# A change to a kernel

A Trainium2 kernel in raw Bass. Each change is traced through the code before it is run; then its result is given, and at the end why.

## The inputs

From the reference program:

~~~python
kernel_name = 'mk_decoder_postln_d1_seqx_r4_7e9924'
~~~

The reference program's inputs, by name, type and shape:

~~~text
x: float32 [4, 1024, 256]
ctx_1024: float32 [4, 77, 256]
L0_attn_w_q: float32 [256, 256]
L0_attn_w_k: float32 [256, 256]
L0_attn_w_v: float32 [256, 256]
L0_attn_w_o: float32 [256, 256]
L0_xattn_Wq: float32 [256, 256]
L0_xattn_bq: float32 [256]
L0_xattn_Wk: float32 [256, 256]
L0_xattn_bk: float32 [256]
L0_xattn_Wv: float32 [256, 256]
L0_xattn_bv: float32 [256]
L0_ffn_gate_w: float32 [256, 8]
L0_ffn_gate_b: float32 [8]
L0_ffn_w1: float32 [8, 256, 1024]
L0_ffn_b1: float32 [8, 1024]
L0_ffn_w2: float32 [8, 1024, 256]
L0_ffn_b2: float32 [8, 256]
~~~

## The kernel

This version passes the check below. Parts that the changes do not touch are left out, as marked.

~~~python
from contextlib import ExitStack
import numpy as np
import concourse.bass as bass
from concourse import mybir
F32, BF16 = mybir.dt.float32, mybir.dt.bfloat16
I32, U32 = mybir.dt.int32, mybir.dt.uint32
ALU, ACT, AX = mybir.AluOpType, mybir.ActivationFunctionType, mybir.AxisListType
P = 128
B, S, D = 4, 1024, 256
C = 77
CP = 96
H, HD = 16, 16
NE, F = 8, 1024
KD = D // P
TB = S // P
NT = B * TB
FT = F // P
NH = B * H
EPS = 1e-5
BETA = D ** -0.5
Q_PARTS = "hhhmml"
K_PARTS = "hmlhmh"
STACK = 16 * len(Q_PARTS)
FULL = STACK + 3
ROWS_E = B * S + P
FFN_TILES = 2 * NT + NE - 1
SPARE = FFN_TILES - 2 * NT
# ... lines 28 to 33 stand in the diff
    def __init__(self, sem, per=0, by=1, credit=0):
        self.sem, self.per, self.by, self.credit = sem, per, by, credit
    def value(self, it, k):
        return it * (self.per * self.by) + (k + self.credit) * self.by
    def wait(self, eng, it, k):
        v = self.value(it, k)
        if isinstance(v, int) and v <= 0:
            return
        eng.wait_ge(self.sem, v)
def settle(eng, sem):
    eng.sem_inc(sem, 1)
def build_program(nc, x, xT, wqT, wkT, wvT, woT, ctxT, cWqT, cbq, cWk, cbk, cWv, cbv,
# ... lines 46 to 49 left out
    g.cbv, g.gate_w, g.gate_b, g.w1, g.b1T, g.w2 = cbv, gate_w, gate_b, w1, b1T, w2
    g.b2, g.eye, g.lower, g.steps, g.out = b2, eye, lower, steps, out
    g.q_dram = nc.dram_tensor("q_stacks", [NH, STACK, S], BF16).ap()
# ... lines 53 to 58 stand in the diff
        g.ident = sb("ident", [P, P])
        g.ident_b = sb("ident_b", [P, P], BF16)
# ... lines 61 to 67 left out
        g.woT_sb = sb("woT_sb", [P, KD, D])
        g.b1_sb = sb("b1T_sb", [P, NE * FT])
        g.fold = sb("fold", [P, KD, B * C])
        g.fold_b = sb("fold_b", [1, B * C])
        g.cv = sb("cv", [CP, B, D])
# ... lines 73 to 81 stand in the diff
        g.made = sem("constants_made")
        g.settled = sem("settled").sem
        g.col = {}
        at = 0
# ... lines 86 to 89 left out
        with nc.sbuf_tensor("v_all", [P, NH, TB, HD], F32) as g.v_all:
# ... lines 91 to 95 left out
def project(nc, g):
    with ExitStack() as st:
        def sb(n, s, d=F32): return st.enter_context(nc.sbuf_tensor(n, s, d))
        def ps(n, s, d=F32): return st.enter_context(nc.psum_tensor(n, s, d))
        def sem(n, **kw): return Ticks(st.enter_context(nc.semaphore(n)), **kw)
        CH = 512
        NC = S // CH
        U = 2
        w_qk = sb("w_qk", [P, 2, KD, D])
        w_v = sb("w_v", [P, KD, D])
# ... lines 106 to 118 stand in the diff
        qk_in = sem("qk_in", by=16)
        v_in = sem("v_in", by=16)
        cross_in = sem("cross_in", by=16)
        x_in = [sem(f"x_in{u}", per=1, by=16 * KD) for u in range(U)]
        NQ = 4 * NC
        NV = TB // 2
        qk_done = sem("qk_done", per=U * NQ, credit=U * NQ)
        v_done = sem("v_done", per=U * NV, credit=U * NV)
        h_done = sem("h_done", per=U * NQ, credit=U * NQ)
# ... lines 128 to 137 left out
        with nc.Block() as block:
# ... lines 139 to 254 left out
            def _(pe):
# ... lines 256 to 259 left out
                with pe.Fori(0, B // U) as it:
                    for u in range(U):
# ... lines 262 to 269 left out
                        for n in range(u * NV, (u + 1) * NV):
                            v_out.wait(pe, it, n - 1)
                            for t in range(2):
                                tok = (2 * (n % NV) + t) * P
                                for k in range(KD):
                                    mm = pe.matmul(pv[n % 2][:, t * D:(t + 1) * D], xs[:, u, k, tok:tok + P],
# ... lines 276 to 278 left out
                for m in range(KD):
                    for k in range(KD):
                        mm = pe.matmul(pc[m][:, 0:B * C], c_w[:, 0, k, m * P:(m + 1) * P], c_x[:, k, :],
                                       start=k == 0, stop=k == KD - 1)
                    mm.then_inc(cross_mm.sem, 1)
                for m in range(KD):
                    cross_k.wait(pe, 0, KD)
                    for k in range(KD):
                        mm = pe.matmul(pc[m][:, 0:B * C], c_w[:, 1, k, m * P:(m + 1) * P], c_k[:, k, :],
# ... lines 288 to 290 left out
                for k in range(KD):
                    mm = pe.matmul(pv[0][0:1, 0:B * C], c_bq[:, k:k + 1], c_k[:, k, :],
                                   start=k == 0, stop=k == KD - 1)
                mm.then_inc(cross_mm.sem, 1)
                rest_done.wait(pe, B // U - 1, U * NQ)
                g.made.wait(pe, 0, 4)
                for b in range(B):
                    for k in range(KD):
                        pe.matmul(pq[b][0:C, 0:D], c_x[:, k, b * C:(b + 1) * C], c_w[:, 2, k, :],
# ... lines 300 to 546 stand in the diff
        def sb(n, s, d=F32): return st.enter_context(nc.sbuf_tensor(n, s, d))
        def ps(n, s, d=F32): return st.enter_context(nc.psum_tensor(n, s, d))
        def sem(n): return st.enter_context(nc.semaphore(n))
# ... lines 550 to 560 stand in the diff
        mv_a, mv_b = (sb(f"mv_{ph}", [P, TB, 2]) for ph in "AB")
        dev_a, dev_b = (sb(f"dev_{ph}", [P, TB]) for ph in "AB")
        rstd_a, rstd_b = (sb(f"rstd_{ph}", [P, TB]) for ph in "AB")
# ... lines 564 to 577 left out
        pos = sb("pos", [P, TB, NE])
        picked = sb("picked", [P, TB, NE])
# ... lines 580 to 593 stand in the diff
        max_done, rec_done, mixed, stat_2_done, aggr_2_done, norm_2_done = (
            sem("nr_max"), sem("rec"), sem("mixed"), sem("stat_2"), sem("aggr_2"), sem("norm_2"))
# ... lines 596 to 606 left out
        set_up, pads_ready, pads_at, pads_in, spare_in = (
            sem(n) for n in ("nr_set_up", "pads_ready", "pads_at", "pads_in", "spare_in"))
        def tile_at(b, t):
            return b * TB + t if 0 <= b < B and 0 <= t < TB else None
        with nc.Block() as block:
            @block.sync
# ... lines 613 to 618 stand in the diff
                            sp.wait_ge(added, TB * it)
                        settle(sp, payload_left)
                        sp.dma_start(x_sb, g.x.rearrange("(b t p) d -> p b t d", p=P, t=TB)[:, it]).then_inc(x_in, 16)
                    for h, late in ((1, 2), (0, 1)):
                        b = it - late
                        if 0 <= b < B:
                            sp.wait_ge(norm_2_done, b * TB + h * G + G)
                            sp.dma_start(g.x2_dram[0:B * S, :].rearrange("(b h t p) d -> p (b h) t d", p=P, t=G, h=2)[:, b * 2 + h],
                                         x2[:, h * G:h * G + G, :]).then_inc(x2_out[h], 16)
# ... lines 628 to 638 left out
                for e in range(NE):
                    row = sp.value_load(pad_i[0:1, e:e + 1], min_val=0, max_val=X_ROWS - P)
                    sp.dma_start(g.xe_dram[bass.ds(row, P), :], pad_rows[:, e, :]).then_inc(pads_in, 16)
                sp.wait_ge(pads_in, 16 * NE)
                for h in range(2):
                    sp.wait_ge(x2_out[h], 16 * B)
# ... lines 645 to 663 stand in the diff
                    if j:
                        pe.wait_ge(b_copied, j)
                    for k in range(KD):
                        mm = pe.transpose(pT_b[:, k, :], x1[:, j % TB, k * P:(k + 1) * P], g.ident[:, :])
                    mm.then_inc(b_turned, 1)
                def score(j):
                    pe.wait_ge(b_copied, j + 1)
                    if j:
                        pe.wait_ge(soft_done, j)
                    own = slice(j // TB * C, j // TB * C + C)
# ... lines 674 to 701 left out
                def ranks(b):
                    pe.wait_ge(route, routed(b, "both"))
                    flat = both[:, :, :].rearrange("p t e -> p (t e)")
# ... lines 705 to 713 left out
                for it in range(B + 2):
                    for tick in range(2 * TB):
# ... lines 716 to 723 left out
                        if (j := tile_at(it - 1, tick - 3)) is not None:
                            cross(j)
                        if (j := tile_at(it - 1, tick - 2)) is not None:
# ... lines 727 to 734 stand in the diff
                            keep_warm(2, TB * min(it, B))
                        if tick == 10 and 0 <= it - 2 < B:
# ... lines 737 to 753 stand in the diff
                        act.wait_ge(scored, j)
                    act.copy(turned_b[:, :, :], pT_b[:, :, :]).then_inc(b_copied, 1)
                def copy_2(j):
# ... lines 757 to 759 left out
                    act.copy(turned_c[:, :, :], pT_c[:, :, :]).then_inc(c_copied, 1)
# ... lines 761 to 767 left out
                def copy_p(j):
                    act.wait_ge(p_turned, j + 1)
                    if j:
                        act.wait_ge(crossed, j)
                    act.copy(prT[:, :], pPT[:, :]).then_inc(p_copied, 1)
# ... lines 773 to 778 stand in the diff
                    act.copy(pay[1][:, t, 0:D], x2[:, t]).then_inc(filled, 1)
                def gap_exp(b):
                    act.wait_ge(route, routed(b, "gap"))
                    act.activation(gap_e[:, :], gap[:, :], ACT.Exp).then_inc(gap_exped, 1)
                for it in range(B + 1):
                    for tick in range(2 * TB):
# ... lines 785 to 788 left out
                        if (j := tile_at(it - 1, tick - 1)) is not None:
                            soft(j)
                        if (j := tile_at(it - 2, tick - 2)) is not None:
# ... lines 792 to 801 stand in the diff
                    copy_2((B - 1) * TB + t)
                for t in range(TB):
# ... lines 804 to 806 left out
            def _(dve):
                def add(j):
                    b, t = divmod(j, TB)
                    dve.wait_ge(projected, j + 1)
# ... lines 811 to 908 left out
                def rows_and_weights(b):
# ... lines 910 to 925 left out
                    dve.reciprocal(first, gap[:, :]).then_inc(route, 1)
                    dve.wait_ge(route, routed(b, "w_first"))
                    dve.tensor_tensor(second, gap_e[:, :], first, ALU.mult).then_inc(route, 1)
# ... lines 929 to 931 left out
                    dve.tensor_copy(pos_i[:, :, :], pos_f[:, :, :]).then_inc(route, 1)
                dve.memset(eps[:, :], EPS).then_inc(set_up, 1)
# ... lines 934 to 942 stand in the diff
                            rec(j)
                        if (j := tile_at(it - 1, tick - 1)) is not None:
                            max_(j)
                        if (j := tile_at(it, tick - 4)) is not None:
# ... lines 947 to 971 left out
                        if 0 <= it - 2 < B:
# ... lines 973 to 978 left out
                            if tick == 11:
                                rows_and_weights(it - 2)
                dve.wait_ge(route, routed(B - 1, "pos_i"))
                tile_table(nc, dve, g, st, pad_i, x1, pads_at)
# ... lines 983 to 988 stand in the diff
                        if 0 <= (b := it - 1) < B:
                            pool.wait_ge(aggr_2_done, b * TB + h * G + G)
                            pool.tensor_tensor(dev_b[:, own], mv_b[:, own, 1], eps[:, 0:G], ALU.add).then_inc(var_2_done, 1)
# ... lines 992 to 1011 left out
def tile_table(nc, dve, g, st, pad_i, room, pads_at):
    def sb(n, s, d=F32): return st.enter_context(nc.sbuf_tensor(n, s, d))
    tabled = st.enter_context(nc.semaphore("tabled"))
    T = FFN_TILES
# ... lines 1016 to 1021 left out
    before = sb("before", [P, T])
    row = sb("row", [P, T])
# ... lines 1024 to 1051 left out
def experts(nc, g):
    U = 8
    IT = -(-FFN_TILES // U)
    XS = 4
    GT = 4
    NG = NT // GT
    with ExitStack() as st:
        def sb(n, s, d=F32): return st.enter_context(nc.sbuf_tensor(n, s, d))
        def ps(n, s, d=F32): return st.enter_context(nc.psum_tensor(n, s, d))
        def sem(n, **kw): return Ticks(st.enter_context(nc.semaphore(n)), **kw)
        b2_sb = sb("b2_sb", [P, NE, D])
# ... lines 1063 to 1069 stand in the diff
        y = [sb(f"y{i}", [P, D]) for i in range(2)]
        pX = [ps(f"pX{i}", [P, KD, P]) for i in range(2)]
        pH = [ps(f"pH{i}", [P, FT, P]) for i in range(2)]
        pY = [ps(f"pY{i}", [P, D]) for i in range(2)]
# ... lines 1074 to 1092 left out
        def over(eng, body):
            body(0)
            with eng.Fori(1, IT - 1) as it:
                body(it)
            body(IT - 1)
# ... lines 1098 to 1102 left out
        def rows(dram, n):
            return dram[n * GT * P:(n + 1) * GT * P, :].rearrange("(p t) d -> p t d", t=GT)
# ... lines 1105 to 1109 left out
                def load(it, tile):
                    row = number(sp, it, tile, 0)
                    if exists(it, tile - XS):
                        kept.wait(sp, it, tile - XS + 1)
                        settle(sp, settled_sp.sem)
                        turned.wait(sp, it, tile - XS + 1)
                        settle(sp, settled_sp.sem)
                    sp.dma_start(xg[tile % XS][:, :], g.xe_dram[bass.ds(row, P), :]).then_inc(x_in[tile % XS].sem, 16)
                for t in range(3):
                    load(0, t)
                def body(it):
                    for u in range(U):
                        if exists(it, u + 3):
                            load(it, u + 3)
# ... lines 1124 to 1159 left out
                def body(it):
                    for u in range(U):
                        if exists(it, u + 1):
                            up(it, u + 1)
                        if exists(it, u + 2):
                            turn_x(it, u + 2)
                        if exists(it, u):
                            down(it, u)
# ... lines 1168 to 1185 left out
                def body(it):
                    for u in range(U):
                        if exists(it, u + 2):
                            copy_x(it, u + 2)
                        if exists(it, u + 1):
                            relu(it, u + 1)
# ... lines 1192 to 1229 left out
                def body(it):
                    for u in range(U):
                        if exists(it, u + 2):
                            copy_w1(it, u + 2)
                            keep(it, u + 2)
                        if exists(it, u):
                            result(it, u)
# ... lines 1237 to 1263 left out
                def body(it):
                    for u in range(U):
                        if exists(it, u):
                            scatter(it, u)
# ... lines 1268 to 1311 left out
~~~

## The check

Each version is built for the chip and then run in the instruction-level simulator with its race detector on. The run must end, and the outputs must be finite and agree with the reference within bounds. A version can fail by a data race, a semaphore race, a deadlock, NaN or inf, wrong values, a read of memory that it has not written, or a refusal by the build. The simulator fills memory that was never written with NaN and refuses most reads of bytes that still belong to an earlier tile.

## Change 1, to the kernel above

~~~diff
--- before.py
+++ after.py
@@ -28,6 +28,8 @@
 X_ROWS = NE * ROWS_E + SPARE * P
 PAYLOAD = 260
 Y_ROWS = B * S + (NE + SPARE) * P
+PER = H // KD
+QC = S // 4
 class Shared:
     pass
 class Ticks:
@@ -53,6 +55,7 @@
     g.k_dram = nc.dram_tensor("k_stacks", [NH, STACK, S], BF16).ap()
     g.xe_dram = nc.dram_tensor("x_by_expert", [X_ROWS, PAYLOAD], F32).ap()
     g.x2_dram = nc.dram_tensor("x2", [Y_ROWS, D], F32).ap()
+    g.r_dram = nc.dram_tensor("reciprocals", [NH // PER, 4 * PER, QC], F32).ap()
     with ExitStack() as st:
         def sb(n, s, d=F32): return st.enter_context(nc.sbuf_tensor(n, s, d))
         def sem(n, **kw): return Ticks(st.enter_context(nc.semaphore(n)), **kw)
@@ -73,9 +76,14 @@
         g.neg_half = sb("neg_half", [P, TB])
         g.w1_sb = sb("w1_sb", [P, NE, KD, F])
         g.table = sb("table", [P, 2, FFN_TILES], I32)
-        g.attn = sb("attn", [P, NH, TB, HD])
-        g.x2_tiles = g.attn[:, :, :, :].rearrange("p h t d -> p (h t d)").rearrange("p (t d) -> p t d", d=D)
-        g.x2_in = sem("x2_in", by=16)
+        g.attn_t = sb("attn_t", [P, B, KD, S])
+        g.o_sums = [None, sb("o_sums1", [4 * PER, QC])]
+        g.o_recs = sb("o_recs", [4 * PER, QC])
+        g.flat = g.attn_t[:, :, :, :].rearrange("p b k s -> p (b k s)")
+        g.x2_tiles = g.flat.rearrange("p (t d) -> p t d", d=D)
+        g.recs_stored, g.reps_in, g.rec_made, g.scaled, g.settled_dma = (
+            sem(n).sem for n in ("recs_stored", "reps_in", "rec_made", "scaled", "settled_dma"))
+        g.o_back, g.sums_back = ([sem(f"{n}{i}").sem for i in range(2)] for n in ("o_back", "sums_back"))
         g.w1_in = sem("w1_in", by=16)
         g.w2_in = sem("w2_in", by=16)
         g.const_in = sem("const_in", by=16)
@@ -106,13 +114,14 @@
         xs = sb("xs", [P, U, KD, S])
         part = sb("part", [P, 4, 3, S], BF16)
         rest = sb("rest", [P, 4, CH])
-        c_x = sb("c_x", [P, KD, B * C])
-        c_w = sb("c_w", [P, 3, KD, D])
+        w1_room = g.w1_sb[:, :, :, :].rearrange("p e k f -> p (e k f)")
+        c_x = w1_room[:, 0:KD * B * C].rearrange("p (k n) -> p k n", k=KD)
+        c_w = w1_room[:, 1024:1024 + 3 * KD * D].rearrange("p (i k d) -> p i k d", i=3, k=KD)
         c_bk = sb("c_bk", [P, KD])
         c_bq = sb("c_bq", [P, KD])
         c_bv = sb("c_bv", [1, D])
-        c_k = sb("c_k", [P, KD, B * C])
-        zeros = g.attn[:, 0:D // (TB * HD)].rearrange("p h t d -> p (h t d)")
+        c_k = w1_room[:, 3072:3072 + KD * B * C].rearrange("p (k n) -> p k n", k=KD)
+        zeros = g.flat[:, 0:D]
         pq = [ps(f"pq{i}", [P, CH]) for i in range(4)]
         pv = [ps(f"pv{i}", [P, CH]) for i in range(2)]
         pc = [ps(f"pc{i}", [P, CH]) for i in range(2)]
@@ -300,247 +309,260 @@
                                   start=k == 0, stop=False)
                     pe.matmul(pq[b][0:C, 0:D], g.ones[0:1, 0:C], c_bv[:, :],
                               start=False, stop=True).then_inc(cross_mm.sem, 1)
+def reciprocals(dve, g, n, quarter):
+    if quarter == 0:
+        dve.wait_ge(g.sums_back[n % 2], 16 * PER * (n // 2 + 1))
+        if n:
+            dve.wait_ge(g.recs_stored, 16 * n)
+    own = slice(quarter * QC // 4, (quarter + 1) * QC // 4)
+    dve.reciprocal(g.o_recs[:, own], g.o_sums[n % 2][:, own]).then_inc(g.rec_made, 1)
+def spread_recs(sp, g, n):
+    sp.wait_ge(g.rec_made, 4 * (n + 1))
+    sp.dma_start(g.r_dram[n], g.o_recs[:, :]).then_inc(g.recs_stored, 16)
+def load_reps(sp, g, n):
+    sp.wait_ge(g.recs_stored, 16 * (n + 1))
+    if n:
+        sp.wait_ge(g.scaled, n)
+        settle(sp, g.settled_dma)
+    for h in range(PER):
+        row = g.r_dram[n, 4 * h:4 * h + 4].rearrange("(o j) q -> o (j q)", o=1)
+        sp.dma_start(g.o_rep[HD * h:HD * (h + 1), :], row.to_broadcast([HD, S])).then_inc(g.reps_in, 16)
+def scale_heads(pool, g, n):
+    b, k = divmod(n, KD)
+    pool.wait_ge(g.o_back[n % 2], 16 * PER * (n // 2 + 1))
+    pool.wait_ge(g.reps_in, 16 * PER * (n + 1))
+    pool.tensor_tensor(g.attn_t[:, b, k, :], g.attn_t[:, b, k, :], g.o_rep[:, :], ALU.mult).then_inc(g.scaled, 1)
 def attend(nc, g):
-    LEAD = 15
-    U = 4
-    UN = U * TB
-    IT = NH // U
+    PAIRS = NH * TB // 2
+    HP = TB // 2
+    LEAD = 2 * HP
+    RING = 4
     HALF = S // 2
     SCALE = float(HD) ** -0.5
     VW = 32
-    W1_PIECES = NE * KD // IT
-    g.w1_loads = IT
+    W1_PIECES = 1
+    g.w1_loads = NE * KD // W1_PIECES
     with ExitStack() as st:
         def sb(n, s, d=F32): return st.enter_context(nc.sbuf_tensor(n, s, d))
         def ps(n, s, d=F32): return st.enter_context(nc.psum_tensor(n, s, d))
-        def sem(n, **kw): return Ticks(st.enter_context(nc.semaphore(n)), **kw)
-        qs = [sb(f"qs{i}", [FULL, S], BF16) for i in range(U)]
-        ks = [sb(f"ks{i}", [FULL, S], BF16) for i in range(U)]
+        def sem(n): return st.enter_context(nc.semaphore(n))
+        o_dram = nc.dram_tensor("attention_out", [NH, P, QC], F32).ap()
+        m_dram = nc.dram_tensor("minus_maxima", [NH, 32, P], BF16).ap()
+        qs = [sb(f"qs{i}", [FULL, S], BF16) for i in range(RING)]
+        ks = [sb(f"ks{i}", [FULL, S], BF16) for i in range(RING)]
         vs = [sb(f"vs{i}", [P, TB, VW]) for i in range(2)]
         ex = [sb(f"ex{i}", [P, S]) for i in range(4)]
-        o_sb = [sb(f"o_sb{i}", [P, D]) for i in range(2)]
-        mx = [sb(f"mx{i}", [P, TB]) for i in range(2)]
-        neg = sb("neg", [P, TB])
+        o_sb = [sb(f"o_sb{i}", [P, QC]) for i in range(2)]
+        g.o_sums[0] = sb("o_sums0", [4 * PER, QC])
+        g.o_rep = sb("o_rep", [P, S])
+        neg = [sb(f"neg{i}", [P, TB]) for i in range(2)]
         left = sb("left", [P, TB])
-        minus = sb("minus", [P, TB])
-        neg_parts = [sb(f"neg_parts{i}", [P, 3, TB], BF16) for i in range(2)]
-        neg_rows = [sb(f"neg_rows{i}", [3 * TB, P], BF16) for i in range(2)]
-        rec = [sb(f"rec{i}", [P, TB]) for i in range(2)]
+        neg_parts = [sb(f"neg_parts{i}", [P, 32], BF16) for i in range(2)]
+        neg_turned = [sb(f"neg_turned{i}", [P, 32], BF16) for i in range(2)]
         pa = [ps(f"pa{i}", [P, S]) for i in range(2)]
         pb = [ps(f"pb{i}", [P, HALF]) for i in range(2)]
-        po = [ps(f"po{i}", [P, HALF]) for i in range(2)]
-        loaded = [sem(f"loaded{i}", per=1, by=32) for i in range(U)]
-        rows_in = [sem(f"rows_in{i}", per=1, by=16) for i in range(U)]
-        a_done = sem("a_done", per=UN)
-        max_done = sem("max_done", per=UN)
-        POOL_OPS = 6
-        pool_step = sem("pool_step", per=POOL_OPS * U)
-        parts_t = sem("parts_t", per=U)
-        parts_out = sem("parts_out", per=U)
-        b_done = sem("b_done", per=2 * UN)
-        e_done = sem("e_done", per=2 * UN)
-        pv_done = sem("pv_done", per=UN)
-        o_out = sem("o_out", per=U)
-        o_t = sem("o_t", per=U)
-        rec_done = sem("rec_done", per=U)
-        norm_done = sem("norm_done", per=U)
+        po = ps("po", [P, QC])
+        loaded = [sem(f"loaded{i}") for i in range(RING)]
+        parts_stored = [sem(f"parts_stored{i}") for i in range(2)]
+        rows_in = [sem(f"rows_in{i}") for i in range(RING)]
+        o_stored = [sem(f"o_stored{i}") for i in range(2)]
+        a_done, max_done, b_done, e_done, pv_done = (sem(n) for n in ("a_done", "max_done", "b_done", "e_done", "pv_done"))
+        v_ready, neg_split, parts_t, o_out = sem("v_ready"), sem("neg_split"), sem("parts_t"), sem("o_out")
         set_up = sem("set_up")
-        def over(eng, body):
-            body(0)
-            with eng.Fori(1, IT - 1) as it:
-                body(it)
-            body(IT - 1)
-        def there(it, i):
-            return not isinstance(it, int) or 0 <= it * U + i < NH
+        settled_dma = g.settled_dma
         with nc.Block() as block:
             @block.sync
             def _(sp):
-                def load(it, i):
-                    b_done.wait(sp, it, 2 * TB * (i - U + 1))
-                    head = it * U + i
-                    sp.dma_start(qs[i % U][0:STACK, :], g.q_dram[bass.ds(head, 1)].rearrange("h r t -> (h r) t")
-                                 ).then_inc(loaded[i % U].sem, 16)
-                    sp.dma_start(ks[i % U][0:STACK, :], g.k_dram[bass.ds(head, 1)].rearrange("h r t -> (h r) t")
-                                 ).then_inc(loaded[i % U].sem, 16)
-                def rows(it, i):
-                    parts_out.wait(sp, it, i + 1)
-                    sp.dma_start(qs[i % U][STACK:FULL, :], neg_rows[i % 2][:, :]).then_inc(rows_in[i % U].sem, 16)
+                def load(i):
+                    if i >= RING:
+                        sp.wait_ge(b_done, 2 * TB * (i - RING + 1))
+                        settle(sp, settled_dma)
+                    sp.dma_start(qs[i % RING][0:STACK, :], g.q_dram[i]).then_inc(loaded[i % RING], 16)
+                    sp.dma_start(ks[i % RING][0:STACK, :], g.k_dram[i]).then_inc(loaded[i % RING], 16)
+                def store_parts(i):
+                    sp.wait_ge(parts_t, i + 1)
+                    sp.dma_start(m_dram[i].rearrange("c (q r) -> q c r", q=4),
+                                 neg_turned[i % 2][:, :]).then_inc(parts_stored[i % 2], 16)
+                def load_rows(i):
+                    sp.wait_ge(parts_stored[i % 2], 16 * (i // 2 + 1))
+                    sp.dma_start(qs[i % RING][STACK:FULL, :], m_dram[i, 0:3 * TB].rearrange("(a t) p -> a (t p)", a=3)
+                                 ).then_inc(rows_in[i % RING], 16)
+                def store_out(i):
+                    sp.wait_ge(o_out, i + 1)
+                    sp.dma_start(o_dram[i], o_sb[i % 2][:, :]).then_inc(o_stored[i % 2], 16)
+                def load_out(i):
+                    b, h = divmod(i, H)
+                    k, h = divmod(h, PER)
+                    sp.wait_ge(o_stored[i % 2], 16 * (i // 2 + 1))
+                    n = i // PER
+                    if h == 0 and n >= 2:
+                        sp.wait_ge(g.scaled, n - 1)
+                        settle(sp, settled_dma)
+                    by_dim = o_dram[i].rearrange("(j c) q -> c j q", j=4)
+                    sp.dma_start(g.attn_t[HD * h:HD * (h + 1), b, k, :].rearrange("c (j q) -> c j q", j=4), by_dim[0:HD]
+                                 ).then_inc(g.o_back[n % 2], 16)
+                    sp.dma_start(g.o_sums[n % 2][4 * h:4 * h + 4, :], by_dim[HD]).then_inc(g.sums_back[n % 2], 16)
                 for i in range(3):
-                    load(0, i)
-                rows(0, 0)
-                def body(it):
-                    for i in range(U):
-                        if there(it, i + 3):
-                            load(it, i + 3)
-                        if there(it, i + 1):
-                            rows(it, i + 1)
-                    sp.dma_start(g.w1_sb[:, :, :, :].rearrange("p e k f -> p (e k) f")[:, bass.ds(it * W1_PIECES, W1_PIECES)],
-                                 g.w1.rearrange("e (k p) f -> p (e k) f", p=P)[:, bass.ds(it * W1_PIECES, W1_PIECES)]
-                                 ).then_inc(g.w1_in.sem, 16)
-                over(sp, body)
+                    load(i)
+                store_parts(0)
+                load_rows(0)
+                for i in range(NH):
+                    if i + 3 < NH:
+                        load(i + 3)
+                    if i + 1 < NH:
+                        store_parts(i + 1)
+                    if i:
+                        store_out(i - 1)
+                    if i + 1 < NH:
+                        load_rows(i + 1)
+                    if i:
+                        load_out(i - 1)
+                    n, s = divmod(i, PER)
+                    if n and s == 2:
+                        spread_recs(sp, g, n - 1)
+                    if n and s == 3:
+                        load_reps(sp, g, n - 1)
+                    if PER <= i < PER + g.w1_loads:
+                        w = i - PER
+                        sp.dma_start(g.w1_sb[:, w // KD, w % KD, :], g.w1[w // KD, w % KD * P:(w % KD + 1) * P, :]
+                                     ).then_inc(g.w1_in.sem, 16)
+                store_out(NH - 1)
+                load_out(NH - 1)
             @block.gpsimd
             def _(pool):
                 one = g.ones[:, :]
-                set_up.wait(pool, 0, U + 3)
+                pool.wait_ge(set_up, RING + 4)
                 g.made.wait(pool, 0, 4)
-                def values(it, i):
-                    pv_done.wait(pool, it, TB * (i - 1))
-                    pool_step.wait(pool, it, POOL_OPS * i)
-                    pool.tensor_tensor(vs[i % 2][:, :, 0:HD],
-                                       g.v_all[:, bass.ds(it * U + i, 1)].rearrange("p h t d -> p (h t) d"),
-                                       one.rearrange("p (t d) -> p t d", t=TB), ALU.mult).then_inc(pool_step.sem, 1)
-                def split(it, i):
-                    max_done.wait(pool, it, TB * (i + 1))
-                    parts_t.wait(pool, it, i - 1)
-                    dst, src = neg_parts[i % 2], mx[i % 2][:, :]
-                    pool_step.wait(pool, it, POOL_OPS * i + 1)
-                    pool.tensor_tensor(neg[:, :], src, minus[:, :], ALU.mult).then_inc(pool_step.sem, 1)
-                    pool_step.wait(pool, it, POOL_OPS * i + 2)
-                    pool.tensor_tensor(dst[:, 0, :], neg[:, :], one[:, 0:TB], ALU.mult).then_inc(pool_step.sem, 1)
-                    pool_step.wait(pool, it, POOL_OPS * i + 3)
-                    pool.tensor_tensor(left[:, :], neg[:, :], dst[:, 0, :], ALU.subtract).then_inc(pool_step.sem, 1)
-                    pool_step.wait(pool, it, POOL_OPS * i + 4)
-                    pool.tensor_tensor(dst[:, 1, :], left[:, :], one[:, 0:TB], ALU.mult).then_inc(pool_step.sem, 1)
-                    pool_step.wait(pool, it, POOL_OPS * i + 5)
-                    pool.tensor_tensor(dst[:, 2, :], left[:, :], dst[:, 1, :], ALU.subtract).then_inc(pool_step.sem, 1)
-                values(0, 0)
-                split(0, 0)
-                def body(it):
-                    for i in range(U):
-                        if there(it, i + 1):
-                            values(it, i + 1)
-                            split(it, i + 1)
-                over(pool, body)
+                def values(i):
+                    if i >= 2:
+                        pool.wait_ge(pv_done, HP * (i - 1))
+                    pool.tensor_tensor(vs[i % 2][:, :, 0:HD], g.v_all[:, i], one.rearrange("p (t d) -> p t d", t=TB),
+                                       ALU.mult).then_inc(v_ready, 1)
+                def split(i):
+                    pool.wait_ge(max_done, TB * (i + 1))
+                    if i >= 2:
+                        pool.wait_ge(parts_t, i - 1)
+                    part = [neg_parts[i % 2][:, TB * a:TB * (a + 1)] for a in range(3)]
+                    src = neg[i % 2][:, :]
+                    pool.tensor_tensor(part[0], src, one[:, 0:TB], ALU.mult).then_inc(neg_split, 1)
+                    pool.wait_ge(neg_split, 4 * i + 1)
+                    pool.tensor_tensor(left[:, :], src, part[0], ALU.subtract).then_inc(neg_split, 1)
+                    pool.wait_ge(neg_split, 4 * i + 2)
+                    pool.tensor_tensor(part[1], left[:, :], one[:, 0:TB], ALU.mult).then_inc(neg_split, 1)
+                    pool.wait_ge(neg_split, 4 * i + 3)
+                    pool.tensor_tensor(part[2], left[:, :], part[1], ALU.subtract).then_inc(neg_split, 1)
+                values(0)
+                split(0)
+                for i in range(NH):
+                    if i + 1 < NH:
+                        split(i + 1)
+                        values(i + 1)
+                    n, s = divmod(i, PER)
+                    if n and s == 4:
+                        scale_heads(pool, g, n - 1)
             @block.tensor
             def _(pe):
-                def score_max(it, n):
+                def score_max(n):
                     i, t = divmod(n, TB)
                     if t == 0:
-                        loaded[i % U].wait(pe, it, i // U + 1)
-                    max_done.wait(pe, it, n - 1)
+                        pe.wait_ge(loaded[i % RING], 32 * (i // RING + 1))
+                    if n >= 2:
+                        pe.wait_ge(max_done, n - 1)
                     for half in range(2):
                         mm = pe.matmul(pa[n % 2][:, half * HALF:(half + 1) * HALF],
-                                       qs[i % U][0:STACK, t * P:(t + 1) * P],
-                                       ks[i % U][0:STACK, half * HALF:(half + 1) * HALF], start=True, stop=True)
-                    mm.then_inc(a_done.sem, 1)
-                def score_exp(it, n):
+                                       qs[i % RING][0:STACK, t * P:(t + 1) * P],
+                                       ks[i % RING][0:STACK, half * HALF:(half + 1) * HALF], start=True, stop=True)
+                    mm.then_inc(a_done, 1)
+                def score_exp(n):
                     i, t = divmod(n, TB)
                     if t == 0:
-                        rows_in[i % U].wait(pe, it, i // U + 1)
+                        pe.wait_ge(rows_in[i % RING], 16 * (i // RING + 1))
                     for half in range(2):
-                        e_done.wait(pe, it, 2 * n - 1 + half)
-                        pe.matmul(pb[half][:, :], ks[i % U][:, t * P:(t + 1) * P],
-                                  qs[i % U][:, half * HALF:(half + 1) * HALF], start=True, stop=True
-                                  ).then_inc(b_done.sem, 1)
-                def values(it, n):
-                    i, t = divmod(n, TB)
-                    if t == 0:
-                        pool_step.wait(pe, it, POOL_OPS * i + 1)
-                        norm_done.wait(pe, it, i - 1)
-                        parts_out.wait(pe, it, i + 1)
-                    e_done.wait(pe, it, 2 * n + 2)
-                    for j in range(4):
-                        mm = pe.matmul(po[i % 2][32 * j:32 * j + VW, 0:D], vs[i % 2][:, t, :],
-                                       ex[n % 4][:, j * D:(j + 1) * D], start=t == 0, stop=t == TB - 1,
-                                       tile_position=(0, 32 * j))
-                    mm.then_inc(pv_done.sem, 1)
-                def turn_output(it, i):
-                    o_out.wait(pe, it, i + 1)
-                    for t in range(2):
-                        mm = pe.transpose(po[i % 2][:, D + t * P:D + (t + 1) * P], o_sb[i % 2][:, t * P:(t + 1) * P],
-                                          g.ident[:, :])
-                    mm.then_inc(o_t.sem, 1)
-                def turn_parts(it, i):
-                    pool_step.wait(pe, it, POOL_OPS * (i + 1))
-                    norm_done.wait(pe, it, i - 1)
-                    pe.transpose(po[i % 2][0:3 * TB, 0:P // 2].bitcast(BF16),
-                                 neg_parts[i % 2][:, :, :].rearrange("p a t -> p (a t)"), g.ident_b[:, :]
-                                 ).then_inc(parts_t.sem, 1)
-                g.const_in.wait(pe, 0, 7)
-                g.made.wait(pe, 0, 4)
-                set_up.wait(pe, 0, U + 2)
-                for n in range(TB):
-                    score_max(0, n)
-                turn_parts(0, 0)
-                for n in range(TB, LEAD):
-                    score_max(0, n)
-                score_exp(0, 0)
-                def body(it):
-                    for n in range(UN):
-                        i, t = divmod(n, TB)
-                        if t == 2 and there(it, i - 1):
-                            turn_output(it, i - 1)
-                        if t == 5 and there(it, i + 1):
-                            turn_parts(it, i + 1)
-                        if there(it, (n + 1) // TB):
-                            score_exp(it, n + 1)
-                        values(it, n)
-                        if there(it, (n + LEAD) // TB):
-                            score_max(it, n + LEAD)
-                over(pe, body)
-                turn_output(IT, -1)
+                        if n:
+                            pe.wait_ge(e_done, 2 * n - 1 + half)
+                        pe.matmul(pb[half][:, :], ks[i % RING][:, t * P:(t + 1) * P],
+                                  qs[i % RING][:, half * HALF:(half + 1) * HALF], start=True, stop=True
+                                  ).then_inc(b_done, 1)
+                def sums(p):
+                    i, s = divmod(p, HP)
+                    if s == 0:
+                        pe.wait_ge(v_ready, i + 1)
+                        if i:
+                            pe.wait_ge(o_out, i)
+                    pe.wait_ge(e_done, 4 * p + 4)
+                    for n in (2 * p, 2 * p + 1):
+                        t = n % TB
+                        for j in range(4):
+                            mm = pe.matmul(po[32 * j:32 * j + VW, :], vs[i % 2][:, t, :],
+                                           ex[n % 4][:, j * QC:(j + 1) * QC], start=t == 0, stop=t == TB - 1,
+                                           tile_position=(0, 32 * j))
+                    mm.then_inc(pv_done, 1)
+                pe.wait_ge(set_up, RING + 4)
+                for n in range(2 * LEAD):
+                    score_max(n)
+                for p in range(PAIRS):
+                    score_exp(2 * p)
+                    if p:
+                        sums(p - 1)
+                    score_exp(2 * p + 1)
+                    if p + LEAD < PAIRS:
+                        score_max(2 * (p + LEAD))
+                        score_max(2 * (p + LEAD) + 1)
+                sums(PAIRS - 1)
             @block.scalar
             def _(act):
-                def exponentials(it, n):
+                def exponentials(n):
                     for half in range(2):
-                        b_done.wait(act, it, 2 * n + 1 + half)
-                        if half == 0:
-                            pv_done.wait(act, it, n - 3)
+                        act.wait_ge(b_done, 2 * n + 1 + half)
+                        if half == 0 and n >= 4:
+                            act.wait_ge(pv_done, (n - 4) // 2 + 1)
                         act.activation(ex[n % 4][:, half * HALF:(half + 1) * HALF], pb[half][:, :], ACT.Exp,
-                                       scale=SCALE).then_inc(e_done.sem, 1)
-                def take_output(it, i):
-                    pv_done.wait(act, it, TB * (i + 1))
-                    o_t.wait(act, it, i - 1)
-                    act.copy(o_sb[i % 2][:, :], po[i % 2][:, 0:D]).then_inc(o_out.sem, 1)
-                def take_parts(it, i):
-                    parts_t.wait(act, it, i + 1)
-                    rows_in[(i - 2) % U].wait(act, it, (i - 2) // U + 1)
-                    act.copy(neg_rows[i % 2][:, :], po[i % 2][0:3 * TB, 0:P // 2].bitcast(BF16)).then_inc(parts_out.sem, 1)
-                take_parts(0, 0)
-                def body(it):
-                    for n in range(UN):
-                        i, t = divmod(n, TB)
-                        exponentials(it, n)
-                        if t == 0 and there(it, i - 1):
-                            take_output(it, i - 1)
-                        if t == 5 and there(it, i + 1):
-                            take_parts(it, i + 1)
-                over(act, body)
-                take_output(IT, -1)
+                                       scale=SCALE).then_inc(e_done, 1)
+                def take_output(i):
+                    act.wait_ge(pv_done, HP * (i + 1))
+                    if i >= 2:
+                        act.wait_ge(o_stored[i % 2], 16 * (i // 2))
+                    act.copy(o_sb[i % 2][:, :], po[:, :]).then_inc(o_out, 1)
+                for p in range(PAIRS):
+                    exponentials(2 * p)
+                    if p and p % HP == 0:
+                        take_output(p // HP - 1)
+                    exponentials(2 * p + 1)
+                take_output(NH - 1)
             @block.vector
             def _(dve):
-                def maxima(it, n):
+                def maxima(n):
                     i, t = divmod(n, TB)
-                    if t == 0:
-                        pool_step.wait(dve, it, POOL_OPS * (i - 1))
-                    a_done.wait(dve, it, n + 1)
-                    dve.tensor_reduce(mx[i % 2][:, t:t + 1], pa[n % 2][:, :], AX.X, ALU.max).then_inc(max_done.sem, 1)
-                def normalise(it, i):
-                    o_t.wait(dve, it, i + 1)
-                    tile = po[i % 2][:, D:2 * D].rearrange("p (t j d) -> p t j d", t=2, j=4)
-                    r = rec[i % 2][:, :].rearrange("p (j t) -> p t j", j=4)
-                    dve.reciprocal(r, tile[:, :, :, HD]).then_inc(rec_done.sem, 1)
-                    rec_done.wait(dve, it, i + 1)
-                    dst = g.attn[:, bass.ds(it * U + i, 1)].rearrange("p h (j t) d -> p t (h j) d", j=4)
-                    dve.tensor_tensor(dst, tile[:, :, :, 0:HD],
-                                      r.rearrange("p t (j o) -> p t j o", o=1).to_broadcast([P, 2, 4, HD]),
-                                      ALU.mult).then_inc(norm_done.sem, 1)
-                for i in range(U):
-                    dve.memset(ks[i][STACK:FULL, :], 1.0).then_inc(set_up.sem, 1)
+                    if t == 0 and i >= 2:
+                        dve.wait_ge(neg_split, 4 * (i - 1))
+                    dve.wait_ge(a_done, n + 1)
+                    dve.tensor_reduce(neg[i % 2][:, t:t + 1], pa[n % 2][:, :], AX.X, ALU.max, negate=True
+                                      ).then_inc(max_done, 1)
+                def turn_parts(i):
+                    dve.wait_ge(neg_split, 4 * (i + 1))
+                    if i >= 2:
+                        dve.wait_ge(parts_stored[i % 2], 16 * (i // 2))
+                    dve.transpose(neg_turned[i % 2][:, :], neg_parts[i % 2][:, :]).then_inc(parts_t, 1)
+                for i in range(RING):
+                    dve.memset(ks[i][STACK:FULL, :], 1.0).then_inc(set_up, 1)
                 for i in range(2):
-                    dve.memset(vs[i][:, :, HD:VW], 1.0).then_inc(set_up.sem, 1)
-                dve.memset(minus[:, :], -1.0).then_inc(set_up.sem, 1)
-                for n in range(LEAD):
-                    maxima(0, n)
-                def body(it):
-                    for n in range(UN):
-                        i, t = divmod(n, TB)
-                        if there(it, (n + LEAD) // TB):
-                            maxima(it, n + LEAD)
-                        if t == 2 and there(it, i - 1):
-                            normalise(it, i - 1)
-                over(dve, body)
-                normalise(IT, -1)
+                    dve.memset(vs[i][:, :, HD:VW], 1.0).then_inc(set_up, 1)
+                for i in range(2):
+                    dve.memset(neg_parts[i][:, :], 0.0).then_inc(set_up, 1)
+                for n in range(2 * LEAD):
+                    maxima(n)
+                    if n == TB + 2:
+                        turn_parts(0)
+                for p in range(PAIRS):
+                    if p + LEAD < PAIRS:
+                        maxima(2 * (p + LEAD))
+                        maxima(2 * (p + LEAD) + 1)
+                    i, s = divmod(p, HP)
+                    if s == 0 and i + 1 < NH:
+                        turn_parts(i + 1)
+                    n, s = divmod(p, HP * PER)
+                    if n and HP + 2 <= s < HP + 6:
+                        reciprocals(dve, g, n - 1, s - HP - 2)
 def norm_route(nc, g):
     G = TB // 2
     with ExitStack() as st:
@@ -550,11 +572,11 @@
         x1 = sb("x1", [P, TB, D])
         x_sb = g.w2_sb[:, NE - 1]
         x2 = sb("x2_sb", [P, TB, D])
-        room = g.attn[:, :, :, :].rearrange("p h t d -> p (h t d)")
+        g.o_rep = x2[:, 0:S // D].rearrange("p t d -> p (t d)")
+        room = g.flat
         pad_rows = room[:, TB * PAYLOAD:(TB + NE + SPARE) * PAYLOAD].rearrange("p (e w) -> p e w", w=PAYLOAD)
         pay = [room[:, 0:TB * PAYLOAD].rearrange("p (t w) -> p t w", w=PAYLOAD), sb("pay1", [P, TB, PAYLOAD])]
-        at = sb("at", [P, D])
-        turned_a, turned_b, turned_c = (sb(f"turned_{ph}", [P, KD, P]) for ph in "ABC")
+        turned_b, turned_c = (sb(f"turned_{ph}", [P, KD, P]) for ph in "BC")
         pr = sb("pr", [P, CP])
         prT = sb("prT", [CP, P])
         stats_a, stats_b = (sb(f"stats_{ph}", [P, TB, 6]) for ph in "AB")
@@ -580,14 +602,14 @@
         pos_f = sb("pos_f", [P, 2, TB])
         pos_i = sb("pos_i", [P, 2, TB], I32)
         pad_i = sb("pad_i", [P, NE], I32)
-        pT_a, pT_b, pT_c = (ps(f"pT_{ph}", [P, KD, P]) for ph in "ABC")
+        pT_b, pT_c = (ps(f"pT_{ph}", [P, KD, P]) for ph in "BC")
         pO_a, pO_b = (ps(f"pO_{ph}", [P, D]) for ph in "AB")
         pS = ps("pS", [P, 512])
         pPT = ps("pPT", [CP, P])
         pG = ps("pG", [P, 3, TB, NE])
-        gathered, a_copied, b_copied, c_copied = sem("gathered"), sem("a_copied"), sem("b_copied"), sem("c_copied")
+        b_copied, c_copied = sem("b_copied"), sem("c_copied")
         soft_done, p_copied, filled, gap_exped = sem("soft_done"), sem("p_copied"), sem("filled"), sem("gap_exped")
-        a_turned, projected, b_turned, scored = sem("a_turned"), sem("projected"), sem("b_turned"), sem("scored")
+        projected, b_turned, scored = sem("projected"), sem("b_turned"), sem("scored")
         p_turned, crossed, c_turned, gated, counted = (
             sem("p_turned"), sem("crossed"), sem("c_turned"), sem("gated"), sem("counted"))
         added, stat_1_done, aggr_1_done, norm_1_done = sem("added"), sem("stat_1"), sem("aggr_1"), sem("norm_1")
@@ -613,6 +635,8 @@
             def _(sp):
                 def load_w2(e):
                     sp.dma_start(g.w2_sb[:, e], g.w2[e].rearrange("(f p) d -> p f d", p=P)).then_inc(g.w2_in.sem, 16)
+                spread_recs(sp, g, NH // PER - 1)
+                load_reps(sp, g, NH // PER - 1)
                 for it in range(B + 2):
                     if it < B:
                         if it:
@@ -645,19 +669,14 @@
                 sp.wait_ge(spare_in, 16)
             @block.tensor
             def _(pe):
-                def turn_a(j):
-                    pe.wait_ge(gathered, j + 1)
-                    if j:
-                        pe.wait_ge(a_copied, j)
-                    for k in range(KD):
-                        mm = pe.transpose(pT_a[:, k, :], at[:, k * P:(k + 1) * P], g.ident[:, :])
-                    mm.then_inc(a_turned, 1)
                 def proj(j):
-                    pe.wait_ge(a_copied, j + 1)
+                    b, t = divmod(j, TB)
+                    pe.wait_ge(g.scaled, KD * (b + 1))
                     if j:
                         pe.wait_ge(added, j)
                     for k in range(KD):
-                        mm = pe.matmul(pO_a[:, :], turned_a[:, k, :], g.woT_sb[:, k, :], start=k == 0, stop=k == KD - 1)
+                        mm = pe.matmul(pO_a[:, :], g.attn_t[:, b, k, t * P:(t + 1) * P], g.woT_sb[:, k, :],
+                                       start=k == 0, stop=k == KD - 1)
                     mm.then_inc(projected, 1)
                 def turn_1(j):
                     pe.wait_ge(norm_1_done, j + 1)
@@ -727,8 +746,6 @@
                             turn_p(j)
                         if (j := tile_at(it, tick - 3)) is not None:
                             proj(j)
-                        if (j := tile_at(it, tick - 2)) is not None:
-                            turn_a(j)
                         if tick == 0:
                             keep_warm(6, TB * min(it - 1, B))
                         if tick == 8:
@@ -737,17 +754,6 @@
                             ranks(it - 2)
             @block.scalar
             def _(act):
-                def gather(j):
-                    b, t = divmod(j, TB)
-                    if j:
-                        act.wait_ge(a_turned, j)
-                    act.copy(at[:, :].rearrange("p (h d) -> p h d", h=H), g.attn[:, b * H:(b + 1) * H, t, :]
-                             ).then_inc(gathered, 1)
-                def copy_a(j):
-                    act.wait_ge(a_turned, j + 1)
-                    if j:
-                        act.wait_ge(projected, j)
-                    act.copy(turned_a[:, :, :], pT_a[:, :, :]).then_inc(a_copied, 1)
                 def copy_1(j):
                     act.wait_ge(b_turned, j + 1)
                     if j:
@@ -773,6 +779,8 @@
                 def fill(j):
                     b, t = divmod(j, TB)
                     act.wait_ge(norm_2_done, j + 1)
+                    if j == 0:
+                        act.wait_ge(projected, TB + 1)
                     if b:
                         act.wait_ge(scattered[t], 32 * b)
                     act.copy(pay[0][:, t, 0:D], x2[:, t])
@@ -792,10 +800,6 @@
                             fill(j)
                         if (j := tile_at(it - 1, tick - 2)) is not None:
                             copy_p(j)
-                        if (j := tile_at(it, tick - 2)) is not None:
-                            copy_a(j)
-                        if (j := tile_at(it, tick - 1)) is not None:
-                            gather(j)
                         if tick == 11 and it >= 2:
                             gap_exp(it - 2)
                 for t in range(TB):
@@ -934,9 +938,11 @@
                 dve.memset(pay[1][:, :, D:PAYLOAD], 0.0).then_inc(set_up, 1)
                 dve.memset(pr[:, C:CP], 0.0).then_inc(set_up, 1)
                 dve.wait_ge(set_up, 3)
+                for quarter in range(4):
+                    reciprocals(dve, g, NH // PER - 1, quarter)
                 for it in range(B + 2):
                     if it == B:
-                        dve.wait_ge(gathered, B * TB)
+                        dve.wait_ge(projected, B * TB)
                         dve.tensor_copy(pad_rows[:, :, D].bitcast(I32), g.step_c[:, g.col["pads"]]).then_inc(pads_ready, 1)
                     for tick in range(2 * TB):
                         if (j := tile_at(it - 1, tick - 2)) is not None:
@@ -983,6 +989,7 @@
             @block.gpsimd
             def _(pool):
                 pool.wait_ge(set_up, 2)
+                scale_heads(pool, g, NH // PER - 1)
                 for it in range(B + 2):
                     for h in range(2):
                         own = slice(h * G, h * G + G)
@@ -1063,7 +1070,7 @@
         xg = [sb(f"xg{i}", [P, PAYLOAD]) for i in range(XS)]
         y_tag = [sb(f"y_tag{i}", [P, 2], I32) for i in range(XS)]
         xgT = [sb(f"xgT{i}", [P, KD, P]) for i in range(2)]
-        w1_e = [g.attn[:, (2 + i) * H:(3 + i) * H].rearrange("p h t d -> p (h t d)").rearrange("p (k f) -> p k f", k=KD)
+        w1_e = [g.flat[:, (2 + i) * KD * F:(3 + i) * KD * F].rearrange("p (k f) -> p k f", k=KD)
                 for i in range(2)]
         hT = [sb(f"hT{i}", [P, FT, P]) for i in range(2)]
         y_raw = sb("y_raw", [P, D])
~~~

### Trace

1. Hunks in order.
 - Constants `PER = 8`, `QC = 256`; DRAM `r_dram`.
 - `attn` becomes `attn_t` [P,4,2,1024], 8192 floats as before; new `o_sums1`, `o_recs` (1 KiB per partition each) and nine semaphores; `g.x2_in` goes.
 - `project`: `c_x`, `c_w`, `c_k` move into `w1_sb`; `zeros` into `g.flat`.
 - New helpers `reciprocals`, `spread_recs`, `load_reps`, `scale_heads`; `attend` is rewritten without loops, with DVE transposes and DRAM round trips.
 - `norm_route`: gather and the A transpose go; group 7 is finished there; `o_rep` aliases `x2`; `fill` and the pads get `projected` waits.
 - `experts`: `w1_e` is cut from `g.flat`.

2. Project overlays. `c_x` takes floats 0:616 of `w1_sb`, `c_w` 1024:2560, `c_k` 3072:3688; the row has 16384. They are disjoint. The first `w1_in` load is issued at `PER <= i`, in the next Block, after PE's reads. `zeros` is floats 0:256; the first write to `attn_t` is in `load_out`, also the next Block.

3. Maxima and split. `neg[i%2]` is rewritten after `neg_split >= 4*(i-1)`: head 2 waits 4, which is split(0). `split` waits `max_done` 8(i+1) and `parts_t` i-1. Its RAW steps wait 4i+1, 4i+2, 4i+3, so Q7 cores are ordered, and `left` is rewritten only after split(i-1) is counted. `negate=True` replaces the multiply by -1.

4. Turned rows. The DVE transposes 32x32 blocks only, says the Trainium skill, so `neg_turned[32q+c, r] = neg_parts[32q+r, c]`. The store's target `"c (q r) -> q c r"` walks q, c, r in the same order, giving `m_dram[c, 32q+r]`. With c = 8a+t, `"(a t) p -> a (t p)"` yields query t*128+p in part a. Columns 24:32 are zeroed by the memset, and pool's `set_up` wait of 8 (4+2+2 increments) covers it. Shapes [4,32,32] against [128,32] differ; the passing kernel already moved [24,128] into [3,1024], and the counts agree (4096).

5. PE and ACT. `pa[n%2]` is reused after n-1 maxima, so tile n-2 is read. Half h of `pb` waits `e_done` 2n-1+h, exactly tile n-1's half. `ex[n%4]` waits pair (n-4)//2. PSUM: 4+2+1 banks. `po` is single: sums of head i wait `o_out` i, and `take_output(i)` waits `pv_done` 4(i+1). Is there a cycle at p=4? PE issues score_exp(8), sums(3), ACT does exponentials(8), then takes head 0, while PE's score_exp(9) waits 17, already raised by half 0 of tile 8. No cycle. Each column tile owns one quadrant, so the four `start` flags clear separate zero regions.

6. SP progress. At i=1: load(4) waits `b_done` 16 (PE p=3); store_parts(2) waits DVE p=4; store_out(0) waits ACT p=4; load_rows(2) then serves PE p=8. For p=4 PE needs rows of head 1 and loads of head 3, both issued at i=0. Middle, n=1: SP i=8 issues load_out(7); DVE at p=38 waits `sums_back[0]` 128. PE by then has its rows for head 9 (SP i=8) and can run until maxima stop it, beyond sums(31), so head 7 arrives. SP i=10 waits `rec_made` 4, finished at DVE p=41; that needs PE p=41, rows of head 10 (SP i=9), heads up to 12 loaded (SP i=9). Pool at i=12 waits `reps_in` 128 from SP i=11, which needs turn_parts(12) at DVE p=44, fed by split(12) at pool i=11. No cycle. At i=63: heads stop cleanly, then store_out(63) and load_out(63).

7. DMA completion. Each `o_stored`, `parts_stored` parity has one store in flight per wait. `o_back` and `sums_back` wait for the full 128 of a group; group n+2 of that parity starts only after `scaled >= n+1`, so no foreign increments fill the count. `o_sums[n%2]` is overwritten after that same wait, which implies `rec_made` for group n-2. `o_recs` waits `recs_stored` 16n; `o_rep` waits `scaled` n.

8. Values. `po` row 32j+c holds dimension c of queries 256j+q; c=16 is the sum. `by_dim[0:HD]` lands at partitions 16h+c, query 256j+q; sums at 4h+j. The replicated row `"(o j) q -> o (j q)"` is the same query order. For i=b*16+k*8+h the partition is D index modulo 128, matching `woT_sb[:, k]`. `proj` waits `scaled` 2(b+1).

9. Group 7. `o_sums1` and `o_recs` outlive `attend`. Waits: `sums_back[1]` 512, `rec_made` 32, `recs_stored` 128, `reps_in` 1024, `scaled` 7: all reached. Can `x2` be written while pool still reads `o_rep`? Batch 0 needs only `scaled` 2, so projection may run ahead. The printed path to `norm_2_done` runs through pool's `dev_b` add, later in pool's program than `scale_heads`. The x2 write itself is left out; likely another pool step after `scale_heads` carries the order.

10. Overlays in `flat`. `pay[0]` is 0:2080, hence batch 0 and 32 tokens of batch 1, tile 8. `fill(0)` waits `projected` 9, which covers tile 8; PE reaches it one `it` earlier. `pad_rows` is 2080:5980, and the DVE waits `projected` 32. `w1_e` starts at 4096 and 6144, the old offsets.

11. Removed waits. PE loses `g.const_in.wait(pe, 0, 7)`, and still reads `ident` and `woT_sb` in `norm_route`. PE waits `made` 4 in `project`; whether that follows all constants, or another wait exists, lies in left-out lines. `g.x2_in` has no printed user. `w1_loads` remains 16.

12. Space. `norm_route` gains 2 KiB of persistent buffers and loses `at` and `turned_a`, 2 KiB. `project` loses about 10.8 KiB of its own buffers and gains the same 2 KiB. `attend` gains `o_rep`, `o_sums0` and the two persistent buffers, about 7 KiB; `experts` gains 2 KiB; neither total can be formed from the print.

13. Weighing. No printed line yields a fault. The riskiest new access is `o_rep` laid over `x2`, closed by pool's program order before the norm steps; next is the dropped `const_in` wait. The forecast is a pass.

Verdict before the run: it passes the check (chance of passing: 79 in 100).

### Result

The version passed the check. It also gave the right result on a Trainium2 chip.

## Why change 1 passed

A near version failed with a semaphore race:

~~~text
SemaphoreRace: DVE (I-11773) waits for semaphore $101 sums_back >= 128, which can be met by SP (I-1005) (incremented it to 16), SP (I-1018) (incremented it to 32), SP (I-1031) (incremented it to 48), SP (I-1044) (incremented it to 64), SP (I-1057) (incremented it to 80), SP (I-1070) (incremented it to 96), SP (I-1083) (incremented it to 112), SP (I-1096) (incremented it to 128) and also by SP (I-1018) (incremented it to 32), SP (I-1031) (incremented it to 48), SP (I-1044) (incremented it to 64), SP (I-1057) (incremented it to 80), SP (I-1070) (incremented it to 96), SP (I-1083) (incremented it to 112), SP (I-1096) (incremented it to 128), SP (I-1110) (incremented it to 144): on hardware the  [cut]
~~~

From that version to this one:

~~~diff
--- before.py
+++ after.py
@@ -82,6 +82,7 @@
         g.flat = g.attn_t[:, :, :, :].rearrange("p b k s -> p (b k s)")
         g.x2_tiles = g.flat.rearrange("p (t d) -> p t d", d=D)
-        g.o_back, g.sums_back, g.recs_stored, g.reps_in, g.rec_made, g.scaled, g.settled_dma = (
-            sem(n).sem for n in ("o_back", "sums_back", "recs_stored", "reps_in", "rec_made", "scaled", "settled_dma"))
+        g.recs_stored, g.reps_in, g.rec_made, g.scaled, g.settled_dma = (
+            sem(n).sem for n in ("recs_stored", "reps_in", "rec_made", "scaled", "settled_dma"))
+        g.o_back, g.sums_back = ([sem(f"{n}{i}").sem for i in range(2)] for n in ("o_back", "sums_back"))
         g.w1_in = sem("w1_in", by=16)
         g.w2_in = sem("w2_in", by=16)
@@ -311,5 +312,5 @@
 def reciprocals(dve, g, n, quarter):
     if quarter == 0:
-        dve.wait_ge(g.sums_back, 16 * PER * (n + 1))
+        dve.wait_ge(g.sums_back[n % 2], 16 * PER * (n // 2 + 1))
         if n:
             dve.wait_ge(g.recs_stored, 16 * n)
@@ -329,5 +330,5 @@
 def scale_heads(pool, g, n):
     b, k = divmod(n, KD)
-    pool.wait_ge(g.o_back, 16 * PER * (n + 1))
+    pool.wait_ge(g.o_back[n % 2], 16 * PER * (n // 2 + 1))
     pool.wait_ge(g.reps_in, 16 * PER * (n + 1))
     pool.tensor_tensor(g.attn_t[:, b, k, :], g.attn_t[:, b, k, :], g.o_rep[:, :], ALU.mult).then_inc(g.scaled, 1)
@@ -396,10 +397,10 @@
                     n = i // PER
                     if h == 0 and n >= 2:
-                        sp.wait_ge(g.rec_made, 4 * (n - 1))
+                        sp.wait_ge(g.scaled, n - 1)
                         settle(sp, settled_dma)
                     by_dim = o_dram[i].rearrange("(j c) q -> c j q", j=4)
                     sp.dma_start(g.attn_t[HD * h:HD * (h + 1), b, k, :].rearrange("c (j q) -> c j q", j=4), by_dim[0:HD]
-                                 ).then_inc(g.o_back, 16)
-                    sp.dma_start(g.o_sums[n % 2][4 * h:4 * h + 4, :], by_dim[HD]).then_inc(g.sums_back, 16)
+                                 ).then_inc(g.o_back[n % 2], 16)
+                    sp.dma_start(g.o_sums[n % 2][4 * h:4 * h + 4, :], by_dim[HD]).then_inc(g.sums_back[n % 2], 16)
                 for i in range(3):
                     load(i)
~~~

The most fragile place is the counting of completions for `load_out`, whose DMAs finish in no fixed order. The near version's message shows it: the DVE's `sums_back >= 128` could be met by the eight SP increments 16 to 128, or by seven of these plus I-1110, the ninth. That ninth transfer would be group 1's first. The near guard `if h == 0 and n >= 2:` held back only groups from 2 on, so group 1 shared the semaphore with group 0 unguarded, and 128 did not prove that all of group 0's sums had landed.

In this version `g.o_back` and `g.sums_back` each become a pair indexed `n % 2`, so group 1 counts elsewhere. Group 2 is the next user of index 0, and `sp.wait_ge(g.scaled, n - 1)` requires `scaled` 1 first. `scale_heads` 0 raises it after waiting for `o_back[0]` 128 and for `reps_in` 128, which follows `rec_made` 4 and so `sums_back[0]` 128. The near version's `rec_made` guard would have vouched for `sums_back` only; that guard kept with paired semaphores was not run.

The rule is in the Trainium skill's DMA page: two DMAs in flight that share one semaphore can fill each other's count, so use one semaphore per in-flight slot. The message applies it.

The trace in hindsight. The forecast was right. Step 7 decided it: it says group n+2 of a parity starts "only after `scaled >= n+1`", so no foreign increments fill the count. For group 2 the code waits `g.scaled` 1, and the near version's message shows the same kind of failure with group 1, which the pairing excludes. Step 13 ranked `o_rep` over `x2` as the riskiest access instead. Steps 9 and 11 lean partly on left-out lines: the x2 write and the wait behind the dropped `const_in`. Step 12 formed no total for `attend` or `experts`. The pass shows that the space fits and that the simulator found no fault in those places.

To carry over. When DMA transfers of successive groups count on one semaphore, check that a later group cannot be issued before every wait on the earlier group's count has passed or the increments which that wait counts have all arrived. With semaphores paired by parity, check that the guard before reuse follows, for each semaphore in the pair and not for one alone, its consumers or the increments they count.
